# A change to a kernel

A Trainium2 kernel in raw Bass. Each change is traced through the code before it is run; then its result is given, and at the end why.

## The inputs

From the reference program:

~~~python
kernel_name = 'mk_conv_attn_hybrid_d2_conv_nchw256_r4_4fe627'
~~~

The reference program's inputs, by name, type and shape:

~~~text
x: float32 [4, 64, 16, 16]
L0_conv_wq: float32 [8, 64]
L0_conv_bq: float32 [8]
L0_conv_wk: float32 [8, 64]
L0_conv_bk: float32 [8]
L0_conv_wv: float32 [8, 64]
L0_conv_bv: float32 [8]
L0_conv_wo: float32 [64, 8]
L0_conv_bo: float32 [64]
L1_attn_Wcq: float32 [64, 24]
L1_attn_q_norm_w: float32 [24]
L1_attn_Wq_nope: float32 [24, 512]
L1_attn_Wq_rope: float32 [24, 256]
L1_attn_Wckv: float32 [64, 32]
L1_attn_kv_norm_w: float32 [32]
L1_attn_Wk_nope: float32 [32, 512]
L1_attn_Wv: float32 [32, 512]
L1_attn_Wk_rope: float32 [64, 16]
L1_attn_W_imp: float32 [64, 1]
L1_attn_Wsel_k: float32 [64, 768]
L1_attn_Wsel_v: float32 [64, 512]
L1_attn_Wwin_k: float32 [64, 768]
L1_attn_Wwin_v: float32 [64, 512]
L1_attn_Wgate: float32 [64, 3]
L1_attn_Wproj: float32 [512, 64]
L1_ffn_U_i: float32 [64, 64]
L1_ffn_V_i: float32 [64, 64]
L1_ffn_b_i: float32 [64]
L1_ffn_U_f: float32 [64, 64]
L1_ffn_V_f: float32 [64, 64]
L1_ffn_b_f: float32 [64]
L1_ffn_U_c: float32 [64, 64]
L1_ffn_V_c: float32 [64, 64]
L1_ffn_b_c: float32 [64]
L1_ffn_U_o: float32 [64, 64]
L1_ffn_V_o: float32 [64, 64]
L1_ffn_b_o: float32 [64]
~~~

## The kernel

This version passes the check below. Parts that the changes do not touch are left out, as marked.

~~~python
from contextlib import ExitStack
import concourse.bass as bass
from concourse import mybir
F32 = mybir.dt.float32
BF16 = mybir.dt.bfloat16
ALU = mybir.AluOpType
ACT = mybir.ActivationFunctionType
AX = mybir.AxisListType
NB, CH, T = 4, 64, 256
INNER = 8
NH, NOPE, ROPE, VD = 16, 32, 16, 32
HD = NOPE + ROPE
RQ, RKV = 24, 32
WINDOW, KEEP = 32, 128
NP = NH // 2
TB = T // 128
MAXROW, ROPEROW = 32, 48
NGRP = NH // 4
CQ, CKV, IMP, GATE = 0, RQ, RQ + RKV, RQ + RKV + 1
NCAT = GATE + 3
QROW, ONEROW, KROW = CH, CH + RQ, CH + 32
SCALE = float(HD) ** -0.5
FIRST = ("pair", "ident", "wqk", "bqk", "wv2", "wo9", "bv9")
STEPS = 8
QN = 64
NC = T // QN
NW = NC * NB
NG = NW * NP
START = 88
def conv_attn_lstm(nc, d, out):
    with ExitStack() as ctx:
        def sb(name, shape, dt=F32):
            return ctx.enter_context(nc.sbuf_tensor(name, shape, dt))
        def sem(name):
            return ctx.enter_context(nc.semaphore(name))
        K1 = [sb(f"K1{i}", [128, NB, NP, 128]) for i in range(TB)]
        KW = [sb(f"KW{i}", [128, NB, NP, 128]) for i in range(TB)]
        KS = sb("KS", [128, NB, NP, KEEP])
        QB = [sb(f"QB{i}", [128, NB, NP, 2 * QN]) for i in range(2)]
        V1 = [sb(f"V1{i}", [128, NB, NH * VD]) for i in range(TB)]
        VW = [sb(f"VW{i}", [128, NB, NH * VD]) for i in range(TB)]
        VS = sb("VS", [128, NB, NH * VD])
# ... lines 43 to 75 left out
        ident, ones = c["ident"], c["ones"]
        WX, WY, WK = (sb(n, [128, NP, 128]) for n in ("WX", "WY", "WK"))
        WV = sb("WV", [128, NH * VD])
        wsv = WK[0:CH, 0:4, :].rearrange("p g n -> p (g n)")
        krw = WK[0:CH, 4, :]
        CQT, SQT, KT = (sb(n, [128, T]) for n in ("CQT", "SQT", "KT"))
        ident16 = sb("ident16", [128, 128], BF16)
        masks16 = sb("masks16", [128, QN + 128], BF16)
        first16 = sb("first16", [128, 2 * QN], BF16)
# ... lines 85 to 95 left out
        csum = sb("csum", [128, NB * TB])
        crec = sb("crec", [128, NB * TB])
        x1 = sb("x1", [128, NB * TB, CH])
        x2 = sb("x2", [128, NB, CH])
        xn = tok[:, :, 0:CH]
        xm = sb("xm", [128, NB, CH])
        bn = sb("bn", [128, NB * TB, 6])
        mv = sb("mv", [128, NB * TB, 2])
        rstd = sb("rstd", [128, NB * TB])
        tokT = sb("tokT", [128, NB, T])
# ... lines 106 to 112 left out
        rank = sb("rank", [128, NB * TB])
        sel = sb("sel", [128, NB, TB])
        pos = sb("pos", [128, TB, NB])
        ra, rb = sb("ra", [128, 2, NB * QN]), sb("rb", [128, 2, NB * QN])
        krp = sb("krp", [128, NB, QN])
        nm, den, rec = (sb(n, [128, 4, 3]) for n in ("nm", "den", "rec"))
        E = sb("E", [128, 4, 512])
        xsT = E[0:CH, 0, :].rearrange("p (b n) -> p b n", b=NB)
        ET = sb("ET", [128, 2, 512])
        OT = sb("OT", [128, 2, NGRP * QN])
        xn2T = sb("xn2T", [CH + 1, T, NB])
        x2T = WY[0:CH].rearrange("p g n -> p (g n)").rearrange("p (b n) -> p b n", b=NB)
        hh = sb("hh", [128, 2 * STEPS, NB])
# ... lines 126 to 128 left out
        bank = [ctx.enter_context(nc.psum_tensor(f"bank{i}", [128, 512], F32)) for i in range(8)]
# ... lines 130 to 132 left out
        S = {n: sem(n) for n in names}
        block = ctx.enter_context(nc.Block())
        D = {"loads": 21 + 18}
        A_ = {"exp": 0, "cpt1": 9, "cpt3": 10, "gate": 11}
        E_BANK, P_BANK = (6, 7, 0, 1), (2, 3, 4, 5)
        S_BANK, T_BANK, O_BANK, LB, PJ = (0, 1, 5), 2, 3, 4, (6, 7)
        Y_AT = 256
        CELL = slice(64, 128)
        ALONE, OB = 192, 0
        def segments(ch):
            n = QN * (ch + 1)
            w = QN if ch == 0 else 128
            return [slice(0, n), slice(n, n + w), slice(n + w, n + w + KEEP)]
        def halves(ch):
            s = segments(ch)
            return [((0, 1), slice(0, s[1].stop)), ((2,), s[2])] if ch == 0 else \
                [((1, 2), slice(s[1].start, s[2].stop)), ((0,), s[0])]
        def blocks(ch):
            s = segments(ch)
            b = [(slice(128 * i, min(128 * i + 128, s[0].stop)), V1[i], min(128, s[0].stop - 128 * i))
                 for i in range(ch // 2 + 1)]
            b.append((s[1], VW[ch // 3], s[1].stop - s[1].start))
            b.append((s[2], VS, KEEP))
            return b
        uses = []
        def use(kind, i, ch, ring):
            at = ring[sum(u[3] in ring for u in uses) % len(ring)]
            uses.append((kind, i, ch, at))
        VALUES = ("V1", "VW", "VX", "VS", "X2T")
# ... lines 162 to 166 left out
        BEFORE = len(uses)
        plain = [[("Q", 0), ("kr", 0)], [("Q", 1), ("KW", 0)], [("K1", 0), ("Q", 2)], [("Q", 3), ("KW", 1)],
                 [("K1", 1), ("Q", 4)], [("Q", 5), ("KW", 2)], [("K1", 2), ("Q", 6)], [("Q", 7), ("KW", 3)],
                 [("K1", 3)]]
        mixed = [[("Q", 0), ("kr", 0)], [("Q", 1), ("KW", 0)], [("K1", 0), ("VW", 0)], [("Q", 2), ("VW", 1)],
                 [("Q", 3), ("KW", 1)], [("K1", 1), ("VW", 2)], [("Q", 4), ("VW", 3)], [("Q", 5), ("KW", 2)],
                 [("K1", 2), ("Q", 6)], [("Q", 7), ("KW", 3)], [("K1", 3), ("V1", 0)], [("V1", 1), ("V1", 2)],
                 [("V1", 3)]]
        M_AT, X_AT, SUM_AT, R_AT, T_AT, EV_AT, PV_AT = 2, 3, 5, 6, 10, 11, 12
        def due(h, later):
            g = (h - later) // 2
            return [g] if (h - later) % 2 == 0 and 0 <= g < NG else []
        def o_at(w):
            return 2 * (NP * w + NP - 1) + PV_AT + 1
        def tail_at(ch):
            return o_at(NB * ch + NB - 1) + 2
        issued, free_at = {}, 0
        waiting = [(ch, pair) for ch in (1, 2, 3) for pair in (mixed if ch == 2 else plain)]
        waiting = [(64 * ch - 62, [(kind, n, ch) for kind, n in pair], 4 if ch == 2 else 6) for ch, pair in waiting]
        waiting += [(16 * (NB + b) + 29, [("VX", b, 2)], 4) for b in range(NB)]
        waiting.sort(key=lambda u: u[0])
        for h in range(4 * 2 * NB * NP + START):
            asked = [(kind, ch, ch) for ch in range(NC) for kind, later in (("X2T", 1), ("XNT", 7))
                     if h == tail_at(ch) + later]
            near = [ch for ch in range(NC) for later in (1, 7) if 0 <= tail_at(ch) + later - h <= 2]
            if waiting and h % 2 == 1 and not near and h >= max(free_at, waiting[0][0]):
                _, asked, every = waiting.pop(0)
                free_at = h + every
            issued[h] = list(range(len(uses), len(uses) + len(asked)))
            for what in asked:
                use(*what, PJ)
        assert not waiting
        def taken_by(values, n):
            return sum((u[0] in VALUES) == values for u in uses[:n])
        def until(kind, ch):
            return max(n for n, u in enumerate(uses) if u[0] == kind and u[2] == ch) + 1
        def taken_in(h):
            return issued.get(h - 1, [])[:1] + issued.get(h - 2, [])[1:2]
        def at(g):
            w = g // NP
            return w // NB, w % NB, g % NP
        def rows(ch):
            return slice(QN * (ch % 2), QN * (ch % 2) + QN)
        def tokens(ch):
            return slice(QN * ch, QN * ch + QN)
        PE = {n: i + 1 for i, n in enumerate(
# ... lines 213 to 231 left out
        def _(pool):
# ... lines 233 to 268 left out
            def queries(n):
# ... lines 270 to 275 left out
                for i in range(2):
                    r = slice(64 * i, 64 * i + 64)
                    if i == 1:
                        pool.wait_ge(S["pq"], 2 * u + 1)
                    nc.gpsimd.tensor_tensor(
                        QB[ch % 2][r, :, p, QN * i:QN * i + QN], ra[r, u % 2, :].rearrange("p (b n) -> p b n", b=NB),
                        rb[r, u % 2, :].rearrange("p (b n) -> p b n", b=NB), ALU.add).then_inc(S["pq"], 1)
                pool.wait_ge(S["pq"], 2 * u + 2)
            def normalise(g):
                pool.wait_ge(S["rc"], g + 1)
# ... lines 286 to 313 left out
        def _(dve):
# ... lines 315 to 319 left out
            def after(value):
                dve.wait_ge(S["dve"], value)
            def link(ins):
                after(inc(ins))
# ... lines 324 to 328 left out
            def rsqrt_turn(y, x, n, r=slice(0, 128)):
                t = rtmp[r, 0:n]
                link(v.scalar_tensor_tensor(out=t, in0=y, scalar=-0.5, in1=y, op0=ALU.mult, op1=ALU.mult))
                link(v.tensor_tensor(t, t, x, ALU.mult))
                link(v.scalar_tensor_tensor(out=y, in0=t, scalar=1.5, in1=y, op0=ALU.add, op1=ALU.mult))
# ... lines 334 to 477 left out
            def halved(o, p):
                return o.rearrange("p (i b n) -> p i b n", i=p, b=NB)
            def project(n):
                kind, i, ch, at_bank = uses[n]
                o = bank[at_bank]
                dve.wait_ge(S["pj_ready"], n + 1)
                if kind == "KS":
                    v.tensor_tensor(KS[:, :, i, :], o[:, :].rearrange("p (b n) -> p b n", b=NB),
                                    KT[:, 0:KEEP].unsqueeze(1).broadcast_to([128, NB, KEEP]),
                                    ALU.mult).then_inc(S["pjd"], 1)
                    return
                if kind == "XNT":
                    v.tensor_copy(xn2T[0:CH, tokens(ch), :].rearrange("p t b -> p b t"),
                                  o[0:CH, 0:256].rearrange("p (b n) -> p b n", b=NB)).then_inc(S["pjd"], 1)
                    return
                here = slice(QN * (ch % 2), QN * (ch % 2) + QN)
                if kind == "kr":
                    v.tensor_tensor(krp[:, :, :], o[:, 0:NB * QN].rearrange("p (b n) -> p b n", b=NB),
                                    KT[:, tokens(ch)].unsqueeze(1).broadcast_to([128, NB, QN]),
                                    ALU.mult).then_inc(S["pjd"], 1)
                elif kind == "KW":
                    for j in range(2):
                        ins = v.tensor_tensor(KW[ch // 2][:, :, 2 * i + j, here], halved(o[:, :], 2)[:, j],
                                              KT[:, tokens(ch)].unsqueeze(1).broadcast_to([128, NB, QN]), ALU.mult)
                    ins.then_inc(S["pjd"], 1)
                elif kind == "K1":
                    if i == 0:
                        dve.wait_ge(S["pjd"], taken_by(False, n))
                    for j in range(2):
                        ins = v.tensor_tensor(K1[ch // 2][:, :, 2 * i + j, here], halved(o[:, :], 2)[:, j],
                                              krp[:, :, :], ALU.add)
                    ins.then_inc(S["pjd"], 1)
                else:
                    u = sum(w[0] == "Q" for w in uses[:n])
                    if u >= 2:
                        dve.wait_ge(S["pq"], 2 * u - 2)
                    for j, (t, table) in enumerate(((ra, CQT), (rb, SQT))):
                        ins = v.tensor_tensor(t[:, u % 2, :].rearrange("p (b n) -> p b n", b=NB), halved(o[:, :], 2)[:, j],
                                              table[:, tokens(ch)].unsqueeze(1).broadcast_to([128, NB, QN]), ALU.mult)
                    ins.then_inc(S["pjd"], 1)
            def maxima(g, part):
                ch = at(g)[0]
                if part == 0:
                    dve.wait_ge(S["s_ready"], g + 1)
                if ch == 1:
                    idx, cols = (0, 1, 2), slice(0, 384)
                else:
                    idx, cols = halves(ch)[part]
                if ch != 1 or part == 0:
                    ins = v.tensor_reduce(nm[:, g % 4, idx[0]:idx[-1] + 1],
                                          bank[S_BANK[g % 3]][:, cols].rearrange("p (s n) -> p s n", s=len(idx)),
                                          AX.X, ALU.max, negate=True)
                    if ch == 1 or part == 1:
                        ins.then_inc(S["mx"], 1)
            def sums(g):
                idx, cols = halves(at(g)[0])[0]
                dve.wait_ge(S["ex"], 2 * g + 1)
                v.tensor_reduce(den[:, g % 4, idx[0]:idx[-1] + 1],
                                E[:, g % 4, cols].rearrange("p (s n) -> p s n", s=2), AX.X, ALU.add
                                ).then_inc(S["dn"], 1)
            def reciprocals(g):
                dve.wait_ge(S["dn"], g + 1)
                dve.wait_ge(S["ex"], 2 * g + 2)
                v.reciprocal(rec[:, g % 4, :], den[:, g % 4, :]).then_inc(S["rc"], 1)
                ch = at(g)[0]
                if ch == 0:
                    dve.wait_ge(S["rc"], g + 1)
                    cols = segments(ch)[2]
                    v.tensor_scalar(E[:, g % 4, cols], E[:, g % 4, cols], rec[:, g % 4, 2:3], None,
                                    ALU.mult).then_inc(S["nv"], 1)
            def outputs(w):
                dve.wait_ge(S["pv"], NGRP * (w + 1))
                v.tensor_copy(OT[:, w % 2, :], bank[O_BANK][:, 0:Y_AT]).then_inc(S["od"], 1)
            def residual(w):
                ch, b = w // NB, w % NB
                r, a = rows(ch), TB * b + ch // 2
                dve.wait_ge(S["yr"], w + 1)
                v.tensor_tensor(x2[r, b, :], x1[r, a, :], bank[O_BANK][r, Y_AT:Y_AT + CH], ALU.add).then_inc(S["x2_done"], 1)
                dve.wait_ge(S["x2_done"], w + 1)
                link(v.bn_stats(bn[r, b, :], x2[r, b, :]))
                link(v.bn_aggr(mv[r, b, :], bn[r, b, :]))
            def tail(ch, step):
                r = rows(ch)
                if step == 0:
                    link(v.tensor_scalar(vare[r, 0:NB], mv[r, 0:NB, 1], 1e-5, None, ALU.add))
                    rsqrt_start(rstd[r, 0:NB], vare[r, 0:NB], NB, r)
                elif step <= 3:
                    rsqrt_turn(rstd[r, 0:NB], vare[r, 0:NB], NB, r)
                elif step <= 5:
                    for b in (0, 1) if step == 4 else (2, 3):
                        v.tensor_scalar(xm[r, b, :], x2[r, b, :], mv[r, b, 0:1], rstd[r, b:b + 1],
                                        ALU.subtract, ALU.mult).then_inc(S["ln_done"], 1)
            def step_start(t):
                prev = (t - 1) % (2 * STEPS)
                dve.wait_ge(S["h_ready"], t + 1)
                v.scalar_tensor_tensor(out=scan[:, 18:30:3], in0=hh[0:CH, prev, :], scalar=0.5,
                                       in1=bank[LB][CELL, 66:76:3], op0=ALU.mult,
                                       op1=ALU.mult).then_inc(S["hc_ready"], 1)
            def step_cell(t):
                dve.wait_ge(S["hc_ready"], t + 1)
                dve.wait_ge(S["t_gate"], t + 1)
                v.tensor_tensor_scan(bank[LB][CELL, 64:76], scan[:, 0:12], scan[:, 16:28], 0.0, ALU.mult,
                                     ALU.add).then_inc(S["c_new"], 1)
# ... lines 581 to 593 left out
            for h in range(START + T):
# ... lines 595 to 597 left out
                for part in range(2):
                    for g in due(h, M_AT + part):
                        maxima(g, part)
                for n in taken_in(h):
                    if uses[n][0] not in VALUES:
                        project(n)
                for w in range(NW):
# ... lines 605 to 607 left out
                        residual(w)
                if t >= 0:
                    step_cell(t)
                for g in due(h, SUM_AT):
                    sums(g)
                for g in due(h, R_AT):
                    reciprocals(g)
                for ch in range(NC):
                    if 1 <= h - tail_at(ch) <= 6:
                        tail(ch, h - tail_at(ch) - 1)
                if t >= 0:
                    step_end(t)
        @block.scalar
        def _(act):
# ... lines 622 to 655 left out
            def exponentials(g, part):
                ch = at(g)[0]
                act.wait_ge(S["mx"], g + 1)
                if part == 0 and g >= 4:
                    act.wait_ge(S["tr"], g - 3)
                for i in halves(ch)[part][0]:
                    cols = segments(ch)[i]
                    kept = {"accum_out": den[:, g % 4, i:i + 1]} if part == 1 else {}
                    ins = a_.activation(E[:, g % 4, cols], bank[S_BANK[g % 3]][:, cols], ACT.Exp,
                                        bias=nm[:, g % 4, i:i + 1], **kept)
                ins.then_inc(S["ex"], 1)
            def turned(g):
                cols = slice(0, 128 * len(blocks(at(g)[0])))
                act.wait_ge(S["tr"], g + 1)
                if g >= 2:
                    act.wait_ge(S["pv"], (g - 2) // 2 + 1)
                a_.activation(ET[:, g % 2, cols], bank[T_BANK][:, cols], ACT.Copy).then_inc(S["eva"], 1)
            def step_gates(t):
                act.wait_ge(S["g_in"], t + 1)
                n = 2 if t >= ALONE else 3
                o = 4 * n * (t % STEPS)
                a_.activation(scan[:, 2:2 + 14 * n].rearrange("p (g x) -> p g x", g=n)[:, :, 0:12:3],
                              bank[LB][0:CH, o:o + 4 * n].rearrange("p (g b) -> p g b", g=n),
                              ACT.Tanh).then_inc(S["t_gate"], 1)
                if t >= ALONE:
                    act.wait_ge(S["o_in"], t - ALONE + 1)
                    o = 4 * (t % STEPS)
                    a_.activation(scan[:, 30:42:3], bank[OB][0:CH, o:o + 4], ACT.Tanh)
            def step_cell(t):
                act.wait_ge(S["c_new"], t + 1)
                a_.activation(bank[LB][CELL, 80:84], bank[LB][CELL, 66:76:3], ACT.Tanh,
                              scale=0.5).then_inc(S["t_cell"], 1)
# ... lines 688 to 690 left out
            for h in range(START + T):
                t = h - START
                if t >= 0:
                    step_gates(t)
                for g in due(h, EV_AT):
                    turned(g)
                if t >= 0:
                    step_cell(t)
                for part in range(2):
# ... lines 700 to 705 left out
        def _(pe):
            mm, tr = nc.tensor.matmul, nc.tensor.transpose
            def part(out, lhsT, rhs, start):
                return mm(out, lhsT, rhs, start=start, stop=True, skip_group_check=True)
            def done(name, ins):
                ins.then_inc(S["pe"], 1)
                order.append(name)
                assert len(order) == PE[name], name
# ... lines 714 to 798 left out
            for a in range(8):
                n = part(bank[3][0:CH, KEEP * (a // 2):KEEP * (a // 2) + KEEP], xn[:, a, :], diag[:, a, :], a == 0)
            done("selT", n)
            def project(n):
                kind, i, ch, at_bank = uses[n]
                o = bank[at_bank]
                same = [m for m in range(n) if uses[m][3] == at_bank]
                if same:
                    values = uses[same[-1]][0] in VALUES
                    pe.wait_ge(S["pja" if values else "pjd"], taken_by(values, same[-1] + 1))
                low, high = slice(0, CH), slice(CH, 128)
                here = slice(128 * (ch // 2), 128 * (ch // 2) + 128)
                if kind in ("X2T", "XNT"):
                    r = rows(ch)
                    if kind == "XNT":
                        pe.wait_ge(S["ln_done"], NB * (ch + 1))
                    else:
                        pe.wait_ge(S["x2_done"], NB * (ch + 1))
                    for b in range(NB):
                        last = tr(o[0:CH, QN * b:QN * b + QN], xm[r, b, :] if kind == "XNT" else x2[r, b, :], ident[r, r])
                elif kind == "kr":
                    last = part(o[:, 0:NB * QN], krw, tokT[low, :, tokens(ch)], True)
                elif kind == "Q":
                    for j, w in enumerate((WX, WY)):
                        last = part(o[:, 256 * j:256 * j + 256], w[high, i, :], tokT[high, :, tokens(ch)], j == 0)
                elif kind == "KW":
                    for j in range(2):
                        last = part(o[:, 256 * j:256 * j + 256], WX[low, 2 * i + j, :], tokT[low, :, tokens(ch)], j == 0)
                elif kind == "K1":
                    for j in range(2):
                        last = part(o[:, 256 * j:256 * j + 256], WK[high, 2 * i + j, :], tokT[high, :, tokens(ch)], j == 0)
                elif kind == "KS":
                    last = part(o[:, :], WY[low, i, :], xsT[:, :, :], True)
                elif kind == "V1":
                    last = part(o[:, :], tokT[high, i, here], WV[high, :], True)
                elif kind == "VW":
                    last = part(o[:, :], tokT[low, i, here], WV[low, :], True)
                elif kind == "VX":
                    last = part(o[:, :], tokT[low, i, QN:QN + 128], WV[low, :], True)
                else:
                    last = part(o[:, :], xsT[:, i, :], wsv, True)
                last.then_inc(S["pj_ready"], 1)
            def scores(g, half):
                ch, b, p = at(g)
                o, (s1, sw, ss) = bank[S_BANK[g % 3]], segments(ch)
                q = QB[ch % 2][:, b, p, :]
                if half == 0:
                    if p == 0 and b == 0:
                        pe.wait_ge(S["pjd"], taken_by(False, until("K1", ch) if ch else BEFORE))
                        pe.wait_ge(S["pq"], 2 * NP * (ch + 1))
                    if g == 2:
                        pe.wait_ge(S["pja"], taken_by(True, BEFORE))
                    if g >= 3:
                        pe.wait_ge(S["ex"], 2 * g - 4)
                    mask = first16 if ch == 0 else masks16
                    part(o[:, s1.stop - QN:sw.stop], ident16[:, :], mask[:, :], True)
                    if ch == 2:
                        part(o[:, sw.start:sw.start + QN], q, KW[0][:, b, p, QN:], False)
                        part(o[:, sw.start + QN:sw.stop], q, KW[1][:, b, p, 0:QN], False)
                    else:
                        part(o[:, sw], q, KW[ch // 2][:, b, p, 0:sw.stop - sw.start], False)
                    part(o[:, ss], q, KS[:, b, p, :], False)
                else:
                    first = min(s1.stop, 128)
                    last = part(o[:, 0:first], q, K1[0][:, b, p, 0:first], False)
                    if s1.stop > 128:
                        last = part(o[:, 128:s1.stop], q, K1[1][:, b, p, 0:s1.stop - 128], False)
                    last.then_inc(S["s_ready"], 1)
            def transposes(g):
                ch = at(g)[0]
                pe.wait_ge(S["nz"], g + 1)
                if ch == 0:
                    pe.wait_ge(S["nv"], g + 1)
                if g >= 1:
                    pe.wait_ge(S["eva"], g)
                for i, (cols, _, n) in enumerate(blocks(ch)):
                    last = tr(bank[T_BANK][0:n, 128 * i:128 * i + 128], E[:, g % 4, cols], ident[:, :])
                last.then_inc(S["tr"], 1)
            def outputs(q):
                g = 2 * q
                ch, b, p = at(g)
                w = g // NP
                pe.wait_ge(S["eva"], g + 2)
                if ch == 2 and p == 0:
                    pe.wait_ge(S["pja"], taken_by(True, [u[:2] for u in uses].index(("VX", b)) + 1))
                if g == 0:
                    pe.wait_ge(S["pja"], taken_by(True, BEFORE))
                if p == 0:
                    pe.wait_ge(S["x2_done"], w)
                cols = slice(QN * (p // 2), QN * (p // 2) + QN)
                for i, (_, val, n) in enumerate(blocks(ch)):
                    for j in range(4):
                        at_ = 128 * i + QN * (j % 2)
                        head = 2 * p + j
                        last = part(bank[O_BANK][32 * j:32 * j + 32, cols], val[0:n, b, VD * head:VD * head + VD],
                                    ET[0:n, j // 2, at_:at_ + QN], i == 0 and p == 0)
                last.then_inc(S["pv"], 1)
            def project_out(w):
                pe.wait_ge(S["od"], w + 1)
                for i in range(NGRP):
                    last = part(bank[O_BANK][rows(w // NB), Y_AT:Y_AT + CH], OT[:, w % 2, QN * i:QN * i + QN],
                                c["wproj"][:, i, :], i == 0)
                last.then_inc(S["yr"], 1)
            def gate_inputs(o, k, gates):
                n = len(gates)
                for i, g in enumerate(gates):
                    part(o[0:CH, 0:4 * n * STEPS].rearrange("p (t g b) -> p t g b", g=n, b=NB)[:, :, i, :],
                         u_half[:, g, :], xn2T[:, k * STEPS:k * STEPS + STEPS, :], i == 0)
# ... lines 907 to 919 left out
            def next_inputs(t):
                if t >= 1:
                    pe.wait_ge(S["t_gate"], t)
                if t % QN == 0:
                    pe.wait_ge(S["pjd"], taken_by(False, until("XNT", t // QN)))
                gate_inputs(bank[LB], t // STEPS, (0, 1) if t >= ALONE else (0, 1, 2))
            pe.wait_ge(S["tok_ready"], 1)
            pe.wait_ge(S["xs_ready"], 1)
            pe.wait_ge(S["pool_c"], D["weights"])
            for n in range(BEFORE):
                project(n)
            for h in range(START + T):
                t = h - START
                if t >= 0:
                    step(t)
                for g in due(h, PV_AT):
                    if g % 2 == 1:
                        outputs(g // 2)
                for i in range(2):
                    for g in due(h, i):
                        scores(g, i)
                for g in due(h, T_AT):
                    transposes(g)
                for w in range(NW):
                    if o_at(w) + 1 == h:
                        project_out(w)
                for n in issued.get(h, ()):
                    project(n)
                if t >= -1 and (t + 1) % STEPS == 0 and t + 1 < T:
                    next_inputs(t + 1)
def _host(inputs):
# ... lines 951 to 981 left out
    kr = heads(KROW, None, np.repeat(i["L1_attn_Wk_rope"][:, None], NH, 1), 0)
    a["wkr"] = np.ascontiguousarray(kr[:, :, 0, :].transpose(1, 0, 2))
    for n, src, one in (("ww", "Wwin_k", 2), ("ws", "Wsel_k", 1)):
# ... lines 985 to 1005 left out
    low = f(-1e30)
# ... lines 1007 to 1015 left out
def kernel(**inputs):
# ... lines 1017 to 1020 left out
    d = {k: nc.dram_tensor(k + "_dram", v.shape, mybir.dt.from_np(v.dtype), kind="ExternalInput").ap()
         for k, v in arrays.items()}
    out = nc.dram_tensor("out_dram", (NB, CH, T), F32, kind="ExternalOutput").ap()
# ... lines 1024 to 1027 left out
~~~

## The check

Each version is built for the chip and then run in the instruction-level simulator with its race detector on. The run must end, and the outputs must be finite and agree with the reference within bounds. A version can fail by a data race, a semaphore race, a deadlock, NaN or inf, wrong values, a read of memory that it has not written, or a refusal by the build. The simulator fills memory that was never written with NaN and refuses most reads of bytes that still belong to an earlier tile.

## Change 1, to the kernel above

~~~diff
--- before.py
+++ after.py
@@ -26,7 +26,8 @@
 NC = T // QN
 NW = NC * NB
 NG = NW * NP
-START = 88
+START = 85
+STREAM, ALONE_STREAM = 3600, 1536
 def conv_attn_lstm(nc, d, out):
     with ExitStack() as ctx:
         def sb(name, shape, dt=F32):
@@ -78,7 +79,8 @@
         WV = sb("WV", [128, NH * VD])
         wsv = WK[0:CH, 0:4, :].rearrange("p g n -> p (g n)")
         krw = WK[0:CH, 4, :]
-        CQT, SQT, KT = (sb(n, [128, T]) for n in ("CQT", "SQT", "KT"))
+        CST, KT = sb("CST", [128, 2, T]), sb("KT", [128, T])
+        CQT, SQT = CST[:, 0, :], CST[:, 1, :]
         ident16 = sb("ident16", [128, 128], BF16)
         masks16 = sb("masks16", [128, QN + 128], BF16)
         first16 = sb("first16", [128, 2 * QN], BF16)
@@ -96,7 +98,6 @@
         csum = sb("csum", [128, NB * TB])
         crec = sb("crec", [128, NB * TB])
         x1 = sb("x1", [128, NB * TB, CH])
-        x2 = sb("x2", [128, NB, CH])
         xn = tok[:, :, 0:CH]
         xm = sb("xm", [128, NB, CH])
         bn = sb("bn", [128, NB * TB, 6])
@@ -113,13 +114,13 @@
         rank = sb("rank", [128, NB * TB])
         sel = sb("sel", [128, NB, TB])
         pos = sb("pos", [128, TB, NB])
-        ra, rb = sb("ra", [128, 2, NB * QN]), sb("rb", [128, 2, NB * QN])
+        rab = sb("rab", [128, 2, 2, NB * QN])
         krp = sb("krp", [128, NB, QN])
         nm, den, rec = (sb(n, [128, 4, 3]) for n in ("nm", "den", "rec"))
         E = sb("E", [128, 4, 512])
         xsT = E[0:CH, 0, :].rearrange("p (b n) -> p b n", b=NB)
-        ET = sb("ET", [128, 2, 512])
-        OT = sb("OT", [128, 2, NGRP * QN])
+        ET = sb("ET", [128, 3, 512])
+        OT = sb("OT", [128, NGRP * QN])
         xn2T = sb("xn2T", [CH + 1, T, NB])
         x2T = WY[0:CH].rearrange("p g n -> p (g n)").rearrange("p (b n) -> p b n", b=NB)
         hh = sb("hh", [128, 2 * STEPS, NB])
@@ -138,7 +139,7 @@
         S_BANK, T_BANK, O_BANK, LB, PJ = (0, 1, 5), 2, 3, 4, (6, 7)
         Y_AT = 256
         CELL = slice(64, 128)
-        ALONE, OB = 192, 0
+        ALONE, OB = 184, 0
         def segments(ch):
             n = QN * (ch + 1)
             w = QN if ch == 0 else 128
@@ -147,6 +148,11 @@
             s = segments(ch)
             return [((0, 1), slice(0, s[1].stop)), ((2,), s[2])] if ch == 0 else \
                 [((1, 2), slice(s[1].start, s[2].stop)), ((0,), s[0])]
+        def summed(ch):
+            s = segments(ch)
+            return ((2,), s[2]) if ch >= 2 else halves(ch)[0]
+        def sum_at(ch):
+            return 4 if ch >= 2 else 5
         def blocks(ch):
             s = segments(ch)
             b = [(slice(128 * i, min(128 * i + 128, s[0].stop)), V1[i], min(128, s[0].stop - 128 * i))
@@ -168,11 +174,11 @@
         plain = [[("Q", 0), ("kr", 0)], [("Q", 1), ("KW", 0)], [("K1", 0), ("Q", 2)], [("Q", 3), ("KW", 1)],
                  [("K1", 1), ("Q", 4)], [("Q", 5), ("KW", 2)], [("K1", 2), ("Q", 6)], [("Q", 7), ("KW", 3)],
                  [("K1", 3)]]
-        mixed = [[("Q", 0), ("kr", 0)], [("Q", 1), ("KW", 0)], [("K1", 0), ("VW", 0)], [("Q", 2), ("VW", 1)],
-                 [("Q", 3), ("KW", 1)], [("K1", 1), ("VW", 2)], [("Q", 4), ("VW", 3)], [("Q", 5), ("KW", 2)],
-                 [("K1", 2), ("Q", 6)], [("Q", 7), ("KW", 3)], [("K1", 3), ("V1", 0)], [("V1", 1), ("V1", 2)],
-                 [("V1", 3)]]
-        M_AT, X_AT, SUM_AT, R_AT, T_AT, EV_AT, PV_AT = 2, 3, 5, 6, 10, 11, 12
+        mixed = [[("Q", 0), ("kr", 0)], [("Q", 1), ("VW", 0)], [("KW", 0), ("V1", 0)], [("Q", 2), ("VW", 1)],
+                 [("KW", 1), ("V1", 1)], [("Q", 3), ("VW", 2)], [("KW", 2), ("V1", 2)], [("Q", 4), ("VW", 3)],
+                 [("KW", 3), ("V1", 3)], [("Q", 5), ("K1", 0)], [("Q", 6), ("K1", 1)], [("Q", 7), ("K1", 2)],
+                 [("K1", 3)]]
+        M_AT, X_AT, R_AT, T_AT, EV_AT, PV_AT = 2, 3, 5, 9, 10, 12
         def due(h, later):
             g = (h - later) // 2
             return [g] if (h - later) % 2 == 0 and 0 <= g < NG else []
@@ -180,31 +186,69 @@
             return 2 * (NP * w + NP - 1) + PV_AT + 1
         def tail_at(ch):
             return o_at(NB * ch + NB - 1) + 2
-        issued, free_at = {}, 0
+        X2T_AT = 1
+        def xnt_at(ch):
+            return 3 if ch == 0 else 7
+        issued, taken, free_at = {}, {}, 0
         waiting = [(ch, pair) for ch in (1, 2, 3) for pair in (mixed if ch == 2 else plain)]
-        waiting = [(64 * ch - 62, [(kind, n, ch) for kind, n in pair], 4 if ch == 2 else 6) for ch, pair in waiting]
-        waiting += [(16 * (NB + b) + 29, [("VX", b, 2)], 4) for b in range(NB)]
+        waiting = [(64 * ch - 63, [(kind, n, ch) for kind, n in pair], 4 if ch == 2 else 6) for ch, pair in waiting]
+        waiting += [(NG + 1 + 12 * b, [("VX", b, 2)], 4) for b in range(NB)]
         waiting.sort(key=lambda u: u[0])
-        for h in range(4 * 2 * NB * NP + START):
-            asked = [(kind, ch, ch) for ch in range(NC) for kind, later in (("X2T", 1), ("XNT", 7))
-                     if h == tail_at(ch) + later]
-            near = [ch for ch in range(NC) for later in (1, 7) if 0 <= tail_at(ch) + later - h <= 2]
-            if waiting and h % 2 == 1 and not near and h >= max(free_at, waiting[0][0]):
-                _, asked, every = waiting.pop(0)
+        TAILS = {tail_at(ch) + later: (kind, ch, ch) for ch in range(NC)
+                 for kind, later in (("X2T", X2T_AT), ("XNT", xnt_at(ch)))}
+        for h in range(2 * NG + START):
+            asked, parts, every = [], [(h, None)], 0
+            if h in TAILS:
+                asked = [TAILS[h]]
+            elif h % 2 == 1 and h >= free_at and not any(x in TAILS for x in range(h - 1, h + 5)):
+                ready = [u for u in waiting if u[0] <= h]
+                if ready:
+                    chosen = min(ready, key=lambda u: (u[1][0][0] != "VX", u[0]))
+                    waiting.remove(chosen)
+                    _, asked, every = chosen
+            if every:
+                parts = [(h, 0), (h + 2, 1)]
                 free_at = h + every
-            issued[h] = list(range(len(uses), len(uses) + len(asked)))
-            for what in asked:
+            first = len(uses)
+            for n, what in enumerate(asked):
                 use(*what, PJ)
+                late = n == 1 and every == 6
+                taken.setdefault(parts[-1][0] + 1 + late, []).append(first + n)
+            for when, part in parts:
+                issued.setdefault(when, []).extend((first + n, part) for n in range(len(asked)))
         assert not waiting
         def taken_by(values, n):
             return sum((u[0] in VALUES) == values for u in uses[:n])
         def until(kind, ch):
             return max(n for n, u in enumerate(uses) if u[0] == kind and u[2] == ch) + 1
         def taken_in(h):
-            return issued.get(h - 1, [])[:1] + issued.get(h - 2, [])[1:2]
+            return taken.get(h, [])
         def at(g):
             w = g // NP
             return w // NB, w % NB, g % NP
+        def streamed(h):
+            n = 0
+            for g in due(h, 0):
+                s = segments(at(g)[0])
+                n += QN + s[1].stop - s[0].stop + 4 * (s[2].stop - s[0].stop)
+            for g in due(h, 1):
+                n += 4 * segments(at(g)[0])[0].stop
+            for g in due(h, T_AT):
+                n += 256 * len(blocks(at(g)[0]))
+            for g in due(h, PV_AT):
+                n += g % 2 * 256 * len(blocks(at(g)[0]))
+            n += 512 * len(issued.get(h, ()))
+            return n
+        def idle_columns(h):
+            if h <= START:
+                return 0
+            if h < 2 * NG:
+                want = STREAM - streamed(h) - streamed(h + 1)
+            elif h - START < ALONE:
+                want = STREAM // 2 - streamed(h)
+            else:
+                want = ALONE_STREAM
+            return 64 * min(max(want // 64, 0), 24)
         def rows(ch):
             return slice(QN * (ch % 2), QN * (ch % 2) + QN)
         def tokens(ch):
@@ -278,8 +322,8 @@
                     if i == 1:
                         pool.wait_ge(S["pq"], 2 * u + 1)
                     nc.gpsimd.tensor_tensor(
-                        QB[ch % 2][r, :, p, QN * i:QN * i + QN], ra[r, u % 2, :].rearrange("p (b n) -> p b n", b=NB),
-                        rb[r, u % 2, :].rearrange("p (b n) -> p b n", b=NB), ALU.add).then_inc(S["pq"], 1)
+                        QB[ch % 2][r, :, p, QN * i:QN * i + QN], rab[r, u % 2, 0, :].rearrange("p (b n) -> p b n", b=NB),
+                        rab[r, u % 2, 1, :].rearrange("p (b n) -> p b n", b=NB), ALU.add).then_inc(S["pq"], 1)
                 pool.wait_ge(S["pq"], 2 * u + 2)
             def normalise(g):
                 pool.wait_ge(S["rc"], g + 1)
@@ -496,25 +540,24 @@
                                     KT[:, tokens(ch)].unsqueeze(1).broadcast_to([128, NB, QN]),
                                     ALU.mult).then_inc(S["pjd"], 1)
                 elif kind == "KW":
-                    for j in range(2):
-                        ins = v.tensor_tensor(KW[ch // 2][:, :, 2 * i + j, here], halved(o[:, :], 2)[:, j],
-                                              KT[:, tokens(ch)].unsqueeze(1).broadcast_to([128, NB, QN]), ALU.mult)
-                    ins.then_inc(S["pjd"], 1)
+                    v.tensor_tensor(KW[ch // 2][:, :, 2 * i:2 * i + 2, here].rearrange("p b j n -> p j b n"),
+                                    halved(o[:, :], 2),
+                                    KT[:, tokens(ch)].unsqueeze(1).unsqueeze(1).broadcast_to([128, 2, NB, QN]),
+                                    ALU.mult).then_inc(S["pjd"], 1)
                 elif kind == "K1":
                     if i == 0:
                         dve.wait_ge(S["pjd"], taken_by(False, n))
-                    for j in range(2):
-                        ins = v.tensor_tensor(K1[ch // 2][:, :, 2 * i + j, here], halved(o[:, :], 2)[:, j],
-                                              krp[:, :, :], ALU.add)
-                    ins.then_inc(S["pjd"], 1)
+                    v.tensor_tensor(K1[ch // 2][:, :, 2 * i:2 * i + 2, here].rearrange("p b j n -> p j b n"),
+                                    halved(o[:, :], 2),
+                                    krp[:, :, :].unsqueeze(1).broadcast_to([128, 2, NB, QN]),
+                                    ALU.add).then_inc(S["pjd"], 1)
                 else:
                     u = sum(w[0] == "Q" for w in uses[:n])
                     if u >= 2:
                         dve.wait_ge(S["pq"], 2 * u - 2)
-                    for j, (t, table) in enumerate(((ra, CQT), (rb, SQT))):
-                        ins = v.tensor_tensor(t[:, u % 2, :].rearrange("p (b n) -> p b n", b=NB), halved(o[:, :], 2)[:, j],
-                                              table[:, tokens(ch)].unsqueeze(1).broadcast_to([128, NB, QN]), ALU.mult)
-                    ins.then_inc(S["pjd"], 1)
+                    v.tensor_tensor(rab[:, u % 2, :, :].rearrange("p i (b n) -> p i b n", b=NB), halved(o[:, :], 2),
+                                    CST[:, :, tokens(ch)].unsqueeze(2).broadcast_to([128, 2, NB, QN]),
+                                    ALU.mult).then_inc(S["pjd"], 1)
             def maxima(g, part):
                 ch = at(g)[0]
                 if part == 0:
@@ -530,10 +573,10 @@
                     if ch == 1 or part == 1:
                         ins.then_inc(S["mx"], 1)
             def sums(g):
-                idx, cols = halves(at(g)[0])[0]
+                idx, cols = summed(at(g)[0])
                 dve.wait_ge(S["ex"], 2 * g + 1)
                 v.tensor_reduce(den[:, g % 4, idx[0]:idx[-1] + 1],
-                                E[:, g % 4, cols].rearrange("p (s n) -> p s n", s=2), AX.X, ALU.add
+                                E[:, g % 4, cols].rearrange("p (s n) -> p s n", s=len(idx)), AX.X, ALU.add
                                 ).then_inc(S["dn"], 1)
             def reciprocals(g):
                 dve.wait_ge(S["dn"], g + 1)
@@ -547,14 +590,14 @@
                                     ALU.mult).then_inc(S["nv"], 1)
             def outputs(w):
                 dve.wait_ge(S["pv"], NGRP * (w + 1))
-                v.tensor_copy(OT[:, w % 2, :], bank[O_BANK][:, 0:Y_AT]).then_inc(S["od"], 1)
+                v.tensor_copy(OT[:, :], bank[O_BANK][:, 0:Y_AT]).then_inc(S["od"], 1)
             def residual(w):
                 ch, b = w // NB, w % NB
                 r, a = rows(ch), TB * b + ch // 2
                 dve.wait_ge(S["yr"], w + 1)
-                v.tensor_tensor(x2[r, b, :], x1[r, a, :], bank[O_BANK][r, Y_AT:Y_AT + CH], ALU.add).then_inc(S["x2_done"], 1)
+                v.tensor_tensor(x1[r, a, :], x1[r, a, :], bank[O_BANK][r, Y_AT:Y_AT + CH], ALU.add).then_inc(S["x2_done"], 1)
                 dve.wait_ge(S["x2_done"], w + 1)
-                link(v.bn_stats(bn[r, b, :], x2[r, b, :]))
+                link(v.bn_stats(bn[r, b, :], x1[r, a, :]))
                 link(v.bn_aggr(mv[r, b, :], bn[r, b, :]))
             def tail(ch, step):
                 r = rows(ch)
@@ -565,7 +608,7 @@
                     rsqrt_turn(rstd[r, 0:NB], vare[r, 0:NB], NB, r)
                 elif step <= 5:
                     for b in (0, 1) if step == 4 else (2, 3):
-                        v.tensor_scalar(xm[r, b, :], x2[r, b, :], mv[r, b, 0:1], rstd[r, b:b + 1],
+                        v.tensor_scalar(xm[r, b, :], x1[r, TB * b + ch // 2, :], mv[r, b, 0:1], rstd[r, b:b + 1],
                                         ALU.subtract, ALU.mult).then_inc(S["ln_done"], 1)
             def step_start(t):
                 prev = (t - 1) % (2 * STEPS)
@@ -598,6 +641,12 @@
                 for part in range(2):
                     for g in due(h, M_AT + part):
                         maxima(g, part)
+                for later in (4, 5):
+                    for g in due(h, later):
+                        if sum_at(at(g)[0]) == later:
+                            sums(g)
+                for g in due(h, R_AT):
+                    reciprocals(g)
                 for n in taken_in(h):
                     if uses[n][0] not in VALUES:
                         project(n)
@@ -608,13 +657,10 @@
                         residual(w)
                 if t >= 0:
                     step_cell(t)
-                for g in due(h, SUM_AT):
-                    sums(g)
-                for g in due(h, R_AT):
-                    reciprocals(g)
                 for ch in range(NC):
-                    if 1 <= h - tail_at(ch) <= 6:
-                        tail(ch, h - tail_at(ch) - 1)
+                    for n in range(6):
+                        if h - tail_at(ch) == (1 + n // 4 if ch == 0 else 1 + n):
+                            tail(ch, n)
                 if t >= 0:
                     step_end(t)
         @block.scalar
@@ -660,16 +706,17 @@
                     act.wait_ge(S["tr"], g - 3)
                 for i in halves(ch)[part][0]:
                     cols = segments(ch)[i]
-                    kept = {"accum_out": den[:, g % 4, i:i + 1]} if part == 1 else {}
+                    kept = {} if i in summed(ch)[0] else {"accum_out": den[:, g % 4, i:i + 1]}
                     ins = a_.activation(E[:, g % 4, cols], bank[S_BANK[g % 3]][:, cols], ACT.Exp,
                                         bias=nm[:, g % 4, i:i + 1], **kept)
                 ins.then_inc(S["ex"], 1)
-            def turned(g):
-                cols = slice(0, 128 * len(blocks(at(g)[0])))
-                act.wait_ge(S["tr"], g + 1)
-                if g >= 2:
-                    act.wait_ge(S["pv"], (g - 2) // 2 + 1)
-                a_.activation(ET[:, g % 2, cols], bank[T_BANK][:, cols], ACT.Copy).then_inc(S["eva"], 1)
+            def turned(g, part):
+                cols = slice(256 * part, min(256 * part + 256, 128 * len(blocks(at(g)[0]))))
+                if part == 0:
+                    act.wait_ge(S["tr"], g + 1)
+                    if g >= 3:
+                        act.wait_ge(S["pv"], (g - 3) // 2 + 1)
+                a_.activation(ET[:, g % 3, cols], bank[T_BANK][:, cols], ACT.Copy).then_inc(S["eva"], 1)
             def step_gates(t):
                 act.wait_ge(S["g_in"], t + 1)
                 n = 2 if t >= ALONE else 3
@@ -692,8 +739,9 @@
                 t = h - START
                 if t >= 0:
                     step_gates(t)
-                for g in due(h, EV_AT):
-                    turned(g)
+                for part in range(2):
+                    for g in due(h, EV_AT + part):
+                        turned(g, part)
                 if t >= 0:
                     step_cell(t)
                 for part in range(2):
@@ -799,15 +847,16 @@
             for a in range(8):
                 n = part(bank[3][0:CH, KEEP * (a // 2):KEEP * (a // 2) + KEEP], xn[:, a, :], diag[:, a, :], a == 0)
             done("selT", n)
-            def project(n):
+            def project(n, which):
                 kind, i, ch, at_bank = uses[n]
                 o = bank[at_bank]
                 same = [m for m in range(n) if uses[m][3] == at_bank]
-                if same:
+                if same and which != 1:
                     values = uses[same[-1]][0] in VALUES
                     pe.wait_ge(S["pja" if values else "pjd"], taken_by(values, same[-1] + 1))
                 low, high = slice(0, CH), slice(CH, 128)
                 here = slice(128 * (ch // 2), 128 * (ch // 2) + 128)
+                last = None
                 if kind in ("X2T", "XNT"):
                     r = rows(ch)
                     if kind == "XNT":
@@ -815,29 +864,39 @@
                     else:
                         pe.wait_ge(S["x2_done"], NB * (ch + 1))
                     for b in range(NB):
-                        last = tr(o[0:CH, QN * b:QN * b + QN], xm[r, b, :] if kind == "XNT" else x2[r, b, :], ident[r, r])
+                        src = xm[r, b, :] if kind == "XNT" else x1[r, TB * b + ch // 2, :]
+                        last = tr(o[0:CH, QN * b:QN * b + QN], src, ident[r, r])
                 elif kind == "kr":
-                    last = part(o[:, 0:NB * QN], krw, tokT[low, :, tokens(ch)], True)
-                elif kind == "Q":
-                    for j, w in enumerate((WX, WY)):
-                        last = part(o[:, 256 * j:256 * j + 256], w[high, i, :], tokT[high, :, tokens(ch)], j == 0)
-                elif kind == "KW":
-                    for j in range(2):
-                        last = part(o[:, 256 * j:256 * j + 256], WX[low, 2 * i + j, :], tokT[low, :, tokens(ch)], j == 0)
-                elif kind == "K1":
-                    for j in range(2):
-                        last = part(o[:, 256 * j:256 * j + 256], WK[high, 2 * i + j, :], tokT[high, :, tokens(ch)], j == 0)
+                    if which != 1:
+                        part(o[:, 0:128], krw, tokT[low, 0:2, tokens(ch)], True)
+                    if which != 0:
+                        last = part(o[:, 128:256], krw, tokT[low, 2:4, tokens(ch)], False)
+                elif kind in ("V1", "VW", "VX", "VS"):
+                    if kind == "V1":
+                        src, w = tokT[high, i, here], WV[high, :]
+                    elif kind == "VS":
+                        src, w = xsT[:, i, :], wsv
+                    else:
+                        src, w = tokT[low, i, here if kind == "VW" else slice(QN, QN + 128)], WV[low, :]
+                    if which != 1:
+                        part(o[:, 0:256], src, w[:, 0:256], True)
+                    if which != 0:
+                        last = part(o[:, 256:512], src, w[:, 256:512], False)
                 elif kind == "KS":
                     last = part(o[:, :], WY[low, i, :], xsT[:, :, :], True)
-                elif kind == "V1":
-                    last = part(o[:, :], tokT[high, i, here], WV[high, :], True)
-                elif kind == "VW":
-                    last = part(o[:, :], tokT[low, i, here], WV[low, :], True)
-                elif kind == "VX":
-                    last = part(o[:, :], tokT[low, i, QN:QN + 128], WV[low, :], True)
                 else:
-                    last = part(o[:, :], xsT[:, i, :], wsv, True)
-                last.then_inc(S["pj_ready"], 1)
+                    for j in range(2):
+                        if which == 1 - j:
+                            continue
+                        if kind == "Q":
+                            w, src = (WX, WY)[j][high, i, :], tokT[high, :, tokens(ch)]
+                        elif kind == "KW":
+                            w, src = WX[low, 2 * i + j, :], tokT[low, :, tokens(ch)]
+                        else:
+                            w, src = WK[high, 2 * i + j, :], tokT[high, :, tokens(ch)]
+                        last = part(o[:, 256 * j:256 * j + 256], w, src, j == 0)
+                if which != 0:
+                    last.then_inc(S["pj_ready"], 1)
             def scores(g, half):
                 ch, b, p = at(g)
                 o, (s1, sw, ss) = bank[S_BANK[g % 3]], segments(ch)
@@ -850,6 +909,7 @@
                         pe.wait_ge(S["pja"], taken_by(True, BEFORE))
                     if g >= 3:
                         pe.wait_ge(S["ex"], 2 * g - 4)
+                    idle(o, idle_columns(2 * g))
                     mask = first16 if ch == 0 else masks16
                     part(o[:, s1.stop - QN:sw.stop], ident16[:, :], mask[:, :], True)
                     if ch == 2:
@@ -864,13 +924,18 @@
                     if s1.stop > 128:
                         last = part(o[:, 128:s1.stop], q, K1[1][:, b, p, 0:s1.stop - 128], False)
                     last.then_inc(S["s_ready"], 1)
+            def idle(o, n):
+                for at_ in range(0, n, 512):
+                    m = min(512, n - at_)
+                    mm(o[:, 0:m], ident16[:, :], ident16[:, 0:64].unsqueeze(1).broadcast_to([128, m // 64, 64]),
+                       start=True, stop=True)
             def transposes(g):
                 ch = at(g)[0]
                 pe.wait_ge(S["nz"], g + 1)
                 if ch == 0:
                     pe.wait_ge(S["nv"], g + 1)
                 if g >= 1:
-                    pe.wait_ge(S["eva"], g)
+                    pe.wait_ge(S["eva"], 2 * g)
                 for i, (cols, _, n) in enumerate(blocks(ch)):
                     last = tr(bank[T_BANK][0:n, 128 * i:128 * i + 128], E[:, g % 4, cols], ident[:, :])
                 last.then_inc(S["tr"], 1)
@@ -878,7 +943,7 @@
                 g = 2 * q
                 ch, b, p = at(g)
                 w = g // NP
-                pe.wait_ge(S["eva"], g + 2)
+                pe.wait_ge(S["eva"], 2 * g + 4)
                 if ch == 2 and p == 0:
                     pe.wait_ge(S["pja"], taken_by(True, [u[:2] for u in uses].index(("VX", b)) + 1))
                 if g == 0:
@@ -891,12 +956,12 @@
                         at_ = 128 * i + QN * (j % 2)
                         head = 2 * p + j
                         last = part(bank[O_BANK][32 * j:32 * j + 32, cols], val[0:n, b, VD * head:VD * head + VD],
-                                    ET[0:n, j // 2, at_:at_ + QN], i == 0 and p == 0)
+                                    ET[0:n, (g + j // 2) % 3, at_:at_ + QN], i == 0 and p == 0)
                 last.then_inc(S["pv"], 1)
             def project_out(w):
                 pe.wait_ge(S["od"], w + 1)
                 for i in range(NGRP):
-                    last = part(bank[O_BANK][rows(w // NB), Y_AT:Y_AT + CH], OT[:, w % 2, QN * i:QN * i + QN],
+                    last = part(bank[O_BANK][rows(w // NB), Y_AT:Y_AT + CH], OT[:, QN * i:QN * i + QN],
                                 c["wproj"][:, i, :], i == 0)
                 last.then_inc(S["yr"], 1)
             def gate_inputs(o, k, gates):
@@ -927,24 +992,28 @@
             pe.wait_ge(S["xs_ready"], 1)
             pe.wait_ge(S["pool_c"], D["weights"])
             for n in range(BEFORE):
-                project(n)
+                project(n, None)
             for h in range(START + T):
                 t = h - START
                 if t >= 0:
                     step(t)
+                for i in range(2):
+                    for g in due(h, i):
+                        scores(g, i)
                 for g in due(h, PV_AT):
                     if g % 2 == 1:
                         outputs(g // 2)
-                for i in range(2):
-                    for g in due(h, i):
-                        scores(g, i)
+                for n, which in issued.get(h, ()):
+                    project(n, which)
                 for g in due(h, T_AT):
                     transposes(g)
                 for w in range(NW):
                     if o_at(w) + 1 == h:
                         project_out(w)
-                for n in issued.get(h, ()):
-                    project(n)
+                if h >= 2 * NG and t < T - 1:
+                    if h == 2 * NG:
+                        pe.wait_ge(S["ex"], 2 * NG - 4)
+                    idle(bank[S_BANK[(NG - 3) % 3]], idle_columns(h))
                 if t >= -1 and (t + 1) % STEPS == 0 and t + 1 < T:
                     next_inputs(t + 1)
 def _host(inputs):
~~~

### Trace

1. The hunks in order.
 - Constants: `START` 88→85; `STREAM` and `ALONE_STREAM` are new.
 - `CQT`, `SQT` become views of `CST`. `x2` goes and `x1` is updated in place. `ra`, `rb` become `rab`. `ET` gets 3 slots, `OT` one. `ALONE` becomes 184.
 - `summed`, `sum_at`: which segments DVE sums, and when.
 - The projection schedule: new `mixed`, new ready times, `TAILS`, a priority for `VX`, parts at h and h+2, `taken`.
 - `streamed`, `idle_columns`: filler matmul counts.
 - Pool `queries` reads `rab`. DVE `project` has merged `KW`, `K1`, `Q` operations.
 - `sums`, `reciprocals` move before `project`. `tail` is quicker for chunk 0.
 - ACT: `accum_out` follows `summed`, and `turned` has two parts, each incrementing `eva`.
 - PE: `project(n, which)`, `idle` in the score banks, `eva` counts doubled, `ET` index mod 3, `scores` before `outputs`, filler at the end.

2. Merged DVE operands. `KW[...][:, :, 2*i:2*i+2, here]` rearranged is [128, 2, 4, 64], as are `halved(o[:, :], 2)` and the twice unsqueezed `KT`. `CST[:, :, tokens(ch)].unsqueeze(2)` gives [128, 2, 1, 64], broadcast to 4. Each has three free dimensions and one PSUM input. The Trainium skill gives tensor-tensor three 3-D patterns beside a channel count, so these fit. Element pairs match the old j loop.

3. Is `den` covered once per segment? For ch 2, part 0 covers segments (1, 2): ACT accumulates 1, `sums` reduces 2 with `s=len(idx)`=1, and part 1 accumulates 0. For ch 0, `sums` takes 0 and 1, ACT takes 2. Reuse of row g%4 is held by `act.wait_ge(S["tr"], g - 3)`, because `transposes` waits `nz`, behind `rc`. Covered.

4. `turned` and `ET`. g=3 writes slot 0, waiting `pv` ≥ 1, the output pair that read g=0. g=4 waits `pv` ≥ 1 (pair 0 holds g=1); g=5 waits 2. `transposes(g)` waits `eva` ≥ 2g, both parts of g−1; `outputs` waits 2g+4, both parts of g and g+1. These counts agree.

5. Single `OT`: `outputs(w)` on DVE waits `pv` ≥ 4(w+1). PE issues `project_out(w-1)` at h=16w+12, before the last pv matmul of w at 16w+26, and the Trainium skill says matmuls complete in program order. That orders the overwrite.

6. `x1` in place: `residual(w)` writes (r, a) once per (ch, b). PE waits `x2_done` ≥ 4(ch+1) before transposing, and no later printed line writes that slice.

7. `idle` in `scores` comes after `pe.wait_ge(S["ex"], 2 * g - 4)`, so that bank's old scores have been read. The mask matmul then starts the bank afresh with `True`. The tail filler uses S_BANK[125 % 3] = bank 5 after `ex` ≥ 252, which is both parts of g=125. No later score uses it.

8. Split projections: part 0 opens the bank with start, part 1 writes other columns without start onto cleared bits, so it overwrites. Only part 1 increments `pj_ready`. The two members of a pair take banks 6 and 7 alternately.

9. Does every projection still reach PE before PE waits for it? `scores` at p=0, b=0 has `pe.wait_ge(S["pjd"], taken_by(False, until("K1", ch) if ch else BEFORE))`. Chunk ch starts at g=32ch, h=64ch: 64, 128, 192. The schedule must place the last `K1` of each chunk earlier in PE's own stream.
 - `o_at(4ch+3)` = 2(32ch+31)+13 = 64ch+75, so `tail_at` = 64ch+77. TAILS: 78 and 80; 142 and 148; 206 and 212; 270 and 276.
 - A pair may start at odd h ≥ `free_at` when h−1..h+4 holds no tail.

10. Chunk 1: ready at 1, every 6: 1, 7, ..., 49. Nine pairs end at 49, the second part at 51, before 64. Chunk 2: ready at 65, every 4: 65, 69, 73. Then 77 to 81 are blocked by 78 and 80, and 83, 87, ..., 119 take the other ten. Part 1 lands at 121, before 128. Both chunks fit.

11. Chunk 3: nine `plain` pairs, ready at 64·3−63 = 129, every 6. `VX` b is ready at 129+12b = 129, 141, 153, 165 and wins by `key=lambda u: (u[1][0][0] != "VX", u[0])`.
 - h=129: VX 0, free 133. h=133: plain 1, free 139.
 - h=139, 141, 143 have 142 in their window; 145, 147, 149 have 148. All blocked.
 - h=151: VX 1, free 155. h=155: VX 2, free 159.
 - h=159: plain 2, free 165. h=165: VX 3, free 169.
 - h=169, 175, 181, 187: plain 3 to 6. Next free 193.
 - h=193, 199: plain 7 and 8. 205 is blocked by 206, and blocking lasts through 213; plain 9, `("K1", 3)`, starts at 215.

12. Does that miss the deadline? At h=192 PE runs `scores(96, 0)`: at(96) is ch 3, b 0, p 0. `until("K1", 3)` is one past the use issued at 215, so the `pjd` count includes plain 7, 8 and 9. Those matmuls stand later in the same PE stream, at h=193 and beyond, and DVE increments `pjd` for them only after `pj_ready`. No other engine can supply the count. The next wait, `pq` ≥ 2·8·4 = 64, also needs Q 6 and Q 7 of chunk 3, in plain 7 and 8.

13. Could the old schedule show the arithmetic wrong? There the list was popped in ready order, three `VX` uses were ready by 125, plain pairs began at 131, and the narrower tail window let 143 through: 131, 137, ..., 179. K1 3 was issued at 179, before 192. The changed ready times of `VX`, its priority and the wider window together lose that margin.

14. Remaining places. `XNT` for ch ≥ 1 is issued at h=64ch+84, the same h as `next_inputs(64ch)`, but ahead of it in PE's loop; DVE takes it at the next h before its own `step_cell`, so no cycle appears. `ALONE`=184 moves the first use of bank 0 for the gate to about h=269; its wait lies in the left-out `step`, so nothing is concluded there. `START`=85 puts `next_inputs(0)` at h=84, after `XNT` 0 at 80.

15. Weighing: the operands, counters and buffers checked hold, and no race was found in the printed lines before that point. The certain fault is PE waiting at h=192 for projections placed behind it in its own queue, on every schedule. The forecast is a deadlock with chunk 3's first scores waiting on `pjd`.

Verdict before the run: it deadlocks (chance of passing: 3 in 100).

### Result

The version deadlocked.

~~~text
DeadlockException: Deadlock detected!
simulate(): machine quiescent with 20 timeline(s) still parked — deadlock:
  core 0 I-3088: parked on SemWait { wait: SyncWait { sync_type: semaphore, id: 131, ant_name: Some("t_gate"), wait_mode: sem_ge_imm, wait_value: Some(109), wait_reg: None }, receive_overhead_ns: 7 }
  core 0 I-5976: parked on SemWait { wait: SyncWait { sync_type: semaphore, id: 129, ant_name: Some("g_in"), wait_mode: sem_ge_imm, wait_value: Some(109), wait_reg: None }, receive_overhead_ns: 8 }
  core 0 I-703: parked on SemWait { wait: SyncWait { sync_type: semaphore, id: 117, ant_name: Some("rc"), wait_mode: sem_ge_imm, wait_value: Some(96), wait_reg: None }, receive_overhead_ns: 35 }
[cut]
~~~

## Trying a fix

Step 12 found it: PE stops in `scores(96, 0)` at h=192, so `g_in` and `t_gate` never reach 109 (t=108, h=193), and DVE never reaches `reciprocals(95)` at h=195, leaving `rc` below 96. The schedule must place chunk 3's last `K1` before h=192.

~~~diff
--- before.py
+++ after.py
@@ -192,5 +192,5 @@
         issued, taken, free_at = {}, {}, 0
         waiting = [(ch, pair) for ch in (1, 2, 3) for pair in (mixed if ch == 2 else plain)]
-        waiting = [(64 * ch - 63, [(kind, n, ch) for kind, n in pair], 4 if ch == 2 else 6) for ch, pair in waiting]
+        waiting = [(64 * ch - 63, [(kind, n, ch) for kind, n in pair], 4 if ch >= 2 else 6) for ch, pair in waiting]
         waiting += [(NG + 1 + 12 * b, [("VX", b, 2)], 4) for b in range(NB)]
         waiting.sort(key=lambda u: u[0])
~~~

With spacing 4, `VX` is issued at 129, 151, 155, 167 and the plain pairs at 133, 137, 159, 163, 171, 175, 179, 183, 187. The last part is at 189, taken at 190, before 192; each `VX` precedes its reader at 142+16b. Consecutive `Q` uses four apart already occur in `mixed`. Left-out pool lines and the unreached `ALONE` phase remain the risk. Chance of passing: 78 in 100.

The patched version passed the check.

The pass confirms that chunk 3's last `K1`, now issued at 187 and 189, reaches PE before the wait at h=192; the patched version was not run on a chip. The patch cures the fault. It gives up the spacing of 6 in chunk 3, and with it the later taking that `late` gives a pair's second member. The forecast names the left-out pool lines only as a risk.

## Why change 1 failed

The deciding rule, an in-order queue whose wait needs work placed behind it, follows from the code; a chip would hang too, as the Trainium skill's page on hangs says of unsatisfiable waits. Before the change, the narrower `near` window and `VX` 0 to 2 issued by 129 kept chunk 3's pairs at 133 to 181.

The trace in hindsight. The forecast was right. Steps 11 and 12 decided it, and their slots and counts recount exactly.

Step 13 is false in its numbers: "plain pairs began at 131" should be 133, because `VX` 2 was popped at 129 with spacing 4. "131, 137, ..., 179" should be 133, 139, ..., 181, and K1 3 was issued at 181, not 179. The old window does let 143 through, but the spacing of 6 puts the third pair at 145. 181 still precedes 192, so its conclusion stands.

The failing run did not test what comes past h=192. The patched version keeps the operands, `x1`, `ET`, the fillers and `ALONE` as the change wrote them, and it passed as a whole, with none of them tested alone. Step 14 left the first use of bank 0 to the unseen `step`; that pass shows no fault there.

To carry over. When a static issue schedule gains wider blackout windows or separately slotted, prioritised items, list every slot of each chunk and check that its last item precedes, in the same engine's stream, the wait that needs it.
